# A change to a kernel

A Trainium2 kernel in raw Bass. Each change is traced through the code before it is run; then its result is given, and at the end why.

## The inputs

From the reference program:

~~~python
kernel_name = 'mk_xattn_ffn_d4_seqx_r8_94c0ba'
~~~

The reference program's inputs, by name, type and shape:

~~~text
x: float32 [32, 64, 128]
ctx_1024: float32 [32, 64, 128]
L0_xattn_ln1_g: float32 [128]
L0_xattn_ln1_b: float32 [128]
L0_xattn_ln2_g: float32 [128]
L0_xattn_ln2_b: float32 [128]
L0_xattn_Wq: float32 [128, 1024]
L0_xattn_Wkv: float32 [128, 2048]
L0_xattn_Wo: float32 [1024, 128]
L0_ffn_ln_gamma: float32 [128]
L0_ffn_ln_beta: float32 [128]
L0_ffn_fc1_q: int32 [128, 512]
L0_ffn_fc1_scales: float32 [1, 512]
L0_ffn_fc1_bias: float32 [512]
L0_ffn_fc2_q: int32 [512, 128]
L0_ffn_fc2_scales: float32 [4, 128]
L0_ffn_fc2_bias: float32 [128]
L1_xattn_Wq: float32 [128, 128]
L1_xattn_bq: float32 [128]
L1_xattn_Wk: float32 [128, 128]
L1_xattn_bk: float32 [128]
L1_xattn_Wv: float32 [128, 128]
L1_xattn_bv: float32 [128]
L1_xattn_Wo: float32 [128, 128]
L1_xattn_bo: float32 [128]
L1_ffn_w_r1: float32 [128, 32]
L1_ffn_b_r1: float32 [32]
L1_ffn_w_r2: float32 [32, 8]
L1_ffn_b_r2: float32 [8]
L1_ffn_w_h1: float32 [128, 32]
L1_ffn_b_h1: float32 [32]
L1_ffn_w_h2: float32 [32, 1]
L1_ffn_b_h2: float32 [1]
L1_ffn_expert_w1: float32 [8, 256, 64]
L1_ffn_expert_b1: float32 [8, 64]
L1_ffn_expert_w2: float32 [8, 64, 384]
L1_ffn_expert_b2: float32 [8, 384]
L1_ffn_w_s1: float32 [256, 64]
L1_ffn_b_s1: float32 [64]
L1_ffn_w_s2: float32 [64, 384]
L1_ffn_b_s2: float32 [384]
L1_ffn_shared_weight: float32 []
L1_ffn_w_f1: float32 [128, 256]
L1_ffn_b_f1: float32 [256]
L1_ffn_w_f2: float32 [256, 128]
L1_ffn_b_f2: float32 [128]
L1_ffn_integration_weight: float32 [128]
L1_ffn_mu: float32 [128]
L2_xattn_Wq: float32 [128, 128]
L2_xattn_bq: float32 [128]
L2_xattn_Wk: float32 [128, 128]
L2_xattn_bk: float32 [128]
L2_xattn_Wv: float32 [128, 128]
L2_xattn_bv: float32 [128]
L2_xattn_Wo: float32 [128, 128]
L2_xattn_bo: float32 [128]
L2_ffn_W_in: float32 [128, 512]
L2_ffn_b_in: float32 [512]
L2_ffn_W_out: float32 [512, 128]
L2_ffn_b_out: float32 [128]
L3_xattn_Wq: float32 [128, 128]
L3_xattn_bq: float32 [128]
L3_xattn_Wk: float32 [128, 128]
L3_xattn_bk: float32 [128]
L3_xattn_Wv: float32 [128, 128]
L3_xattn_bv: float32 [128]
L3_xattn_Wo: float32 [128, 128]
L3_xattn_bo: float32 [128]
L3_ffn_gate_w: float32 [8, 128]
L3_ffn_weight: float32 [8, 128, 128]
~~~

## The kernel

This version passes the check below. Parts that the changes do not touch are left out, as marked.

~~~python
from contextlib import ExitStack
import numpy as np
import concourse.bass as bass
from concourse import mybir
F32 = mybir.dt.float32
BF16 = mybir.dt.bfloat16
I32 = mybir.dt.int32
U32 = mybir.dt.uint32
ALU = mybir.AluOpType
ACT = mybir.ActivationFunctionType
AX = mybir.AxisListType
B, S, D = 32, 64, 128
P = 128
TILES = B * S // P
# ... lines 15 to 18 left out
H2 = 16
DH2 = D // H2
# ... lines 21 to 23 left out
E, HE = 8, 64
# ... lines 25 to 28 left out
    def __init__(self, n, pair=None):
        self.n, self.pair = n, pair
    def __sub__(self, k):
        return At(self.n - k, self.pair)
    def times(self, a, b=0):
        v = a * self.n + b
        return v if self.pair is None else self.pair * (2 * a) + v
    def valid(self, tiles):
        return 0 <= self.n < tiles
# ... lines 38 to 40 left out
    def plan(self, order, tiles, last):
        fills = Fills({job: b if isinstance(b, tuple) else (b, b) for job, b, _ in order})
        for step in range(tiles + last):
            for job, _, lag in order:
                if 0 <= step - lag < tiles:
                    k = fills.banks[job][(step - lag) % 2]
                    fills.at[job, step - lag] = self.count[k]
                    self.count[k] += 1
        fills.per_pair = [sum((b[0] == k) + (b[1] == k) for b in fills.banks.values()) for k in range(BANKS)]
        return fills
# ... lines 51 to 57 left out
        fills.per_pair = [self.count[k] - start[k] for k in range(BANKS)]
# ... lines 59 to 61 left out
class Fills:
    def __init__(self, banks):
        self.at, self.banks, self.per_pair = {}, banks, None
    def bank(self, job, t):
        return self.banks[job][t.n % 2]
    def before(self, job, t, more=0):
        v = self.at[job, t.n] + more
        return v if t.pair is None else t.pair * self.per_pair[self.bank(job, t)] + v
def run_steps(engine, tiles, last, body):
    lead = last + last % 2
    for n in range(lead):
        body(At(n))
    if tiles > lead:
        with engine.Fori(0, (tiles - lead) // 2) as pair:
            body(At(lead, pair))
            body(At(lead + 1, pair))
    for n in range(max(tiles, lead), tiles + last):
        body(At(n))
# ... lines 80 to 100 left out
CONST, NCONST = pack([("ident", P), ("two", HE), ("head", H2), ("half", 2), ("iota", E), ("m1", P),
                      ("m2", S), ("m3", S), ("sel", EC * P), ("selw", 2 * P)])
def build(nc, A, out, stop=99):
    banks = Banks()
    ctx = ExitStack()
    with ctx:
# ... lines 107 to 124 left out
        const = sb("const", [P, NCONST])
# ... lines 126 to 137 left out
        def mat(table, at, name):
            s, n = at[name]
            return table[:, s:s + n]
        ident = mat(const, CONST, "ident")
# ... lines 142 to 162 left out
        yln = sb("yln", [P, 2, NORMS, D])
# ... lines 164 to 176 left out
        def ps(k, n=512, m=0):
            return psum[:, k, m:m + n]
        full = [sem(f"bank_full{k}") for k in range(BANKS)]
        free = [sem(f"bank_free{k}") for k in range(BANKS)]
        def fill(pe, plan, job, t):
            pe.wait_ge(free[plan.bank(job, t)], plan.before(job, t, 1))
        def filled(eng, plan, job, t):
            eng.wait_ge(full[plan.bank(job, t)], plan.before(job, t, 1))
        def stored(eng, plan, job, t):
            eng.wait_ge(free[plan.bank(job, t)], plan.before(job, t, 2))
        pe_parts, act_parts, dve_parts, pool_parts, sp_parts = [], [], [], [], []
# ... lines 188 to 217 left out
        def pool_setup(pool):
            for k in range(BANKS):
                pool.memset(epsv[:, 0:1] if k % 2 == 0 else epsv[:, 1:2], EPS if k % 2 == 0 else -0.5) \
                    .then_inc(free[k], 1) if k < 2 else pool.sem_inc(free[k], 1)
# ... lines 222 to 251 left out
        def dve_setup(dve):
            have(dve, "const")
            nc.vector.tensor_copy(identb[:, :], ident)
            nc.vector.tensor_copy(m1b[:, :], mat(const, CONST, "m1"))
            for n in range(2):
                m = nc.vector.tensor_copy(m23b[:, n, :].rearrange("p (h k) -> p h k", k=S),
                                          mat(const, CONST, f"m{n + 2}").unsqueeze(1).to_broadcast((P, 8, S)))
            m.then_inc(consts_ready, 1)
            nc.vector.tensor_copy(selb[:, :, :], mat(const, CONST, "sel")[0:96, :])
# ... lines 261 to 266 left out
            nc.vector.tensor_scalar(f0hb[:, :], mat(rows, ROWS, "f0_b2"), 0.5, None, ALU.mult).then_inc(f0_int, 1)
            dve.wait_ge(f0_int, 2)
            nc.vector.scalar_tensor_tensor(out=f0w1[:, :], in0=f0w1[:, :], scalar=-128.0, in1=mat(rows, ROWS, "f0_s1"),
                                           op0=ALU.add, op1=ALU.mult).then_inc(f0w_ready, 1)
            nc.vector.tensor_scalar(f0w2[:, :, :], f0w2[:, :, :], -128.0, 0.5, ALU.add, ALU.mult).then_inc(f0_int, 1)
            dve.wait_ge(f0_int, 4)
            nc.vector.tensor_tensor(f0w2[:, :, :].rearrange("p c d -> p (c d)"), f0w2[:, :, :].rearrange("p c d -> p (c d)"),
                                    mat(rows, ROWS, "f0_s2"), ALU.mult).then_inc(f0w_ready, 1)
        def dve_setup2(dve):
# ... lines 276 to 281 left out
            nc.vector.tensor_scalar(dv("hba"), vec("b_s2", 0), 0.5, None, ALU.mult)
            nc.vector.tensor_scalar(dv("hbg"), vec("b_s2", 2), 0.5, None, ALU.mult)
            nc.vector.tensor_scalar(dv("hbh2"), vec("b_h2"), 0.5, None, ALU.mult)
            nc.vector.tensor_scalar(dv("hiw"), vec("iw"), 0.5, None, ALU.mult)
            dve.wait_ge(sw_tanh, 1)
            nc.vector.tensor_scalar(dv("omsw"), dv("tanh"), -0.5, 0.5, ALU.mult, ALU.add)
            nc.vector.tensor_scalar(dv("sw"), dv("tanh"), 0.5, 0.5, ALU.mult, ALU.add).then_inc(f1_derived_ready, 1)
            dve.wait_ge(loaded_be2, 48)
            link(nc.vector.tensor_copy(be2p[:, 0, :], be2[:, :]))
            link(nc.vector.tensor_tensor(be2[:, :], be2[:, :], be2p[:, 0, :], ALU.subtract))
            link(nc.vector.tensor_copy(be2p[:, 1, :], be2[:, :]))
            link(nc.vector.tensor_tensor(be2[:, :], be2[:, :], be2p[:, 1, :], ALU.subtract))
# ... lines 294 to 297 left out
        pe_parts.append(pe_setup)
        act_parts.append(act_setup)
        dve_parts.append(dve_setup)
        dve_parts.append(dve_setup2)
        pool_parts.append(pool_setup)
        class Norm:
# ... lines 304 to 317 left out
            def root(self, pool, t, base):
                u, n = t.n % 2, t.times(1, base + 1)
                pool.wait_ge(self.var_done, n)
                pool.tensor_tensor(ve[:, u, self.i:self.i + 1], mv[:, u, self.i, 1:2], epsv[:, 0:1], ALU.add) \
# ... lines 322 to 325 left out
            def apply(self, dve, src, t, base):
                u, n = t.n % 2, t.times(1, base + 1)
                dve.wait_ge(self.rstd_done, n)
                nc.vector.tensor_scalar(yln[:, u, self.i, :], src, mv[:, u, self.i, 0:1], rstd[:, u, self.i:self.i + 1],
                                        ALU.subtract, ALU.mult).then_inc(self.y_ready, 1)
        def carry(eng, name):
            eng.sem_inc(sem(f"{name}_carried"), 1)
# ... lines 333 to 339 left out
        def cols(table, t, n=P):
            return table[:, t.n * n:(t.n + 1) * n] if t.pair is None else table[:, bass.ds(t.times(n), n)]
        def xt(t):
            return cols(x_tok, t)
        class Tail:
            def __init__(self, plan, bias, double=False, affine=None, ready=None):
# ... lines 346 to 351 left out
                self.biasbase = 0 if self.prev is None else self.prev.biasbase + len(self.prev.bias) * TILES
                tails.append(self)
            def add(self, dve, t, job="out", scale=None):
                k = self.plan.bank(job, t)
                filled(dve, self.plan, job, t)
                if self.prev is not None and self.prev.bias:
                    n = len(self.prev.bias)
                    dve.wait_ge(bias_added, t.times(n, self.prev.biasbase + n))
                if scale is None:
                    nc.vector.tensor_tensor(xt(t), xt(t), ps(k, P), ALU.add).then_inc(free[k], 1)
                else:
                    nc.vector.scalar_tensor_tensor(out=xt(t), in0=ps(k, P), scalar=scale, in1=xt(t),
                                                   op0=ALU.mult, op1=ALU.add).then_inc(free[k], 1)
                stored(dve, self.plan, job, t)
                if not self.last:
                    normA.stats(dve, xt(t), t, self.base)
            last = False
# ... lines 369 to 376 stand in the diff
                normA.apply(dve, xt(t), t, self.base)
            def add_bias(self, pool, t):
                n = len(self.bias)
                if n:
                    pool.wait_ge(normA.y_ready, t.times(1, self.base + 1))
                for k, b in enumerate(self.bias):
                    b = yln[:, t.n % 2, 0, :] if isinstance(b, str) else b
                    if k:
                        pool.wait_ge(bias_added, t.times(n, self.biasbase + k))
                    carry(pool, "pool")
                    pool.tensor_tensor(xt(t), xt(t), b, ALU.add).then_inc(bias_added, 1)
            def stats2(self, dve, t):
                dve.wait_ge(normA.y_ready, t.times(1, self.base + 1))
# ... lines 390 to 392 left out
            def apply2(self, dve, t):
                self.turned(dve, t)
                normB.apply(dve, yln[:, t.n % 2, 0, :], t, self.base2)
            def turn(self, pe, t):
                norm, base = (normB, self.base2) if self.double else (normA, self.base)
                k = self.plan.bank("lnt", t)
                fill(pe, self.plan, "lnt", t)
                pe.wait_ge(norm.y_ready, t.times(1, base + 1))
                nc.tensor.transpose(ps(k, P), yln[:, t.n % 2, norm.i, :], ident).then_inc(full[k], 1)
            def store(self, act, t):
                k = self.plan.bank("lnt", t)
                filled(act, self.plan, "lnt", t)
# ... lines 405 to 410 left out
                if self.ready is not None:
                    stored(act, self.plan, "lnt", t)
                    act.sem_inc(self.ready, 1)
        def lnT_of(eng, tail, t):
            if tail.ready is not None:
                eng.wait_ge(tail.ready, t.times(1, 1))
            else:
                stored(eng, tail.plan, "lnt", t)
        a0 = banks.plan([("s0a", 0, 3), ("s0b", 1, 3), ("s1a", 2, 3), ("s1b", 3, 3), ("out", 4, 4),
                         ("q0", 5, 2), ("q1", 6, 2), ("q2", 7, 2), ("q3", 4, 2), ("key", 5, 2),
                         ("lat", 7, 1), ("lnt", 6, 6),
# ... lines 422 to 438 left out
        def a0_pe(pe, step):
            t = step - 3
            if t.valid(TILES):
                u = t.n % 2
                for b in range(2):
                    for half in range(2):
                        job = f"s{b}{'ab'[half]}"
                        fill(pe, a0, job, t)
                        if b == 0 and half == 0:
                            for c in range(4):
                                stored(pe, a0, f"q{c}", t)
                        for j in range(4):
                            h = 8 * half + 2 * j
# ... lines 452 to 455 left out
            if t.valid(TILES):
                u = t.n % 2
                fill(pe, a0, "out", t)
# ... lines 459 to 464 left out
            if t.valid(TILES):
                u = t.n % 2
                stored(pe, a0, "lat", t)
                for c in range(4):
                    fill(pe, a0, f"q{c}", t)
                    for j in range(4):
                        m = nc.tensor.matmul(ps(a0.bank(f"q{c}", t), P, j * P), sclA[:, 4 * c + j, :], kvT[:, u, :, S:P],
                                             start=True, stop=True)
                    m.then_inc(full[a0.bank(f"q{c}", t)], 1)
                fill(pe, a0, "key", t)
                for b in range(2):
                    m = nc.tensor.transpose(ps(a0.bank("key", t), P, b * P), kvT[:, u, b, :], ident)
                m.then_inc(full[a0.bank("key", t)], 1)
            t = step - 1
            if t.valid(TILES):
                u = t.n % 2
                fill(pe, a0, "lat", t)
                pe.wait_ge(normC.y_ready, t.times(1, 1))
                nc.tensor.transpose(ps(a0.bank("lat", t), P), yln[:, u, normC.i, :], ident)
                pe.wait_ge(norm02.y_ready, t.times(1, 1))
                nc.tensor.transpose(ps(a0.bank("lat", t), P, P), yln[:, u, norm02.i, :], ident).then_inc(full[a0.bank("lat", t)], 1)
# ... lines 486 to 489 left out
            if t.valid(TILES):
                u = t.n % 2
                for b in range(2):
                    for half in range(2):
                        job = f"t{b}{'ab'[half]}"
                        fill(pe, a0, job, t)
                        pe.wait_ge(a0_probs, t.times(4, 2 * b + half + 1))
# ... lines 497 to 550 left out
        def a0_dve(dve, step):
            t = step - 3
            if t.valid(TILES):
                for b in range(2):
                    filled(dve, a0, f"s{b}a", t)
                    filled(dve, a0, f"s{b}b", t)
                    nc.vector.tensor_reduce(negmax0[:, b, :], psum[:, 2 * b:2 * b + 2, :].rearrange("p a (g k) -> p (a g) k", g=4),
                                            AX.X, ALU.max, negate=True).then_inc(a0_max, 1)
# ... lines 559 to 571 left out
            if t.valid(TILES):
                stored(dve, a0, "s0a", t)
                stored(dve, a0, "s0b", t)
                nc.vector.reciprocal(rsum0[:, 0, :], sum0[:, 0, :]).then_inc(a0_rsum, 1)
# ... lines 576 to 579 left out
            if t.valid(TILES):
                stored(dve, a0, "s1a", t)
                stored(dve, a0, "s1b", t)
                nc.vector.reciprocal(rsum0[:, 1, :], sum0[:, 1, :]).then_inc(a0_rsum, 1)
# ... lines 584 to 608 left out
        def a0_pool(pool, step):
# ... lines 610 to 619 left out
            for b in range(2):
                t = step - 3
                if t.valid(TILES):
                    pool.wait_ge(a0_rsum, t.times(2, b + 1))
                    for half in range(2):
                        g = slice(4 * half, 4 * half + 4)
                        pool.tensor_tensor(p0[:, b, g, :], e0[:, b, g, :], rsum0[:, b, g].unsqueeze(2).to_broadcast((P, 4, P)),
                                           ALU.mult).then_inc(a0_probs, 1)
# ... lines 628 to 701 left out
        def wgt(n, w):
            return mat(wa, WA, f"a{n}{w}")
        def a1_pe(pe, step):
# ... lines 705 to 719 left out
            if t.valid(TILES):
# ... lines 721 to 723 left out
                nc.tensor.matmul(ps(k, D), y1[:, u, :], wgt(1, "o"), start=True, stop=True).then_inc(full[k], 1)
            t = step
            if t.valid(TILES):
# ... lines 727 to 734 left out
                nc.tensor.matmul(ps(k, P), wgt(1, "q"), cols(lnT, t), start=True, stop=True).then_inc(full[k], 1)
                k = a1.bank("v", t)
                fill(pe, a1, "v", t)
                nc.tensor.matmul(ps(k, P), ctile[:, u, :], wgt(1, "v"), start=True, stop=True).then_inc(full[k], 1)
# ... lines 739 to 742 left out
            if t.valid(TILES):
# ... lines 744 to 746 left out
                nc.tensor.transpose(ps(k, P), p1[:, u, :], ident).then_inc(full[k], 1)
# ... lines 748 to 770 left out
        def a1_dve(dve, step):
            t = step - 1
            if t.valid(TILES):
                u, k = t.n % 2, a1.bank("s", t)
                filled(dve, a1, "s", t)
                nc.vector.tensor_reduce(sm1[:, u, 0:1], ps(k, P), AX.X, ALU.max, negate=True).then_inc(a1_max, 1)
            t = step - 2
            if t.valid(TILES):
                u, k = t.n % 2, a1.bank("att", t)
                filled(dve, a1, "att", t)
                nc.vector.scalar_tensor_tensor(out=y1[:, u, :], in0=ps(k, P), scalar=vec("a1_bv"), in1=cols(lnT, t),
                                               op0=ALU.add, op1=ALU.add).then_inc(free[k], 1)
# ... lines 783 to 788 left out
            if t.valid(TILES):
                u = t.n % 2
                stored(dve, a1, "s", t)
                nc.vector.reciprocal(sm1[:, u, 2:3], sm1[:, u, 1:2]).then_inc(a1_rsum, 1)
                dve.wait_ge(a1_rsum, t.times(1, 1))
                nc.vector.tensor_scalar(p1[:, u, :], e1[:, u, :], sm1[:, u, 2:3], None, ALU.mult).then_inc(a1_probs, 1)
# ... lines 795 to 863 left out
        def s1(name):
# ... lines 865 to 873 left out
        def tiles_ready(eng, tail, t):
            eng.wait_ge(free[tail.plan.banks["lnt"][0]], t.times(TC, tail.plan.at["lnt", 0] + TC + 1))
        def w1(name, a=0, b=None, rows_=P):
            s0, n = W1F[name]
# ... lines 878 to 946 left out
                                m = nc.tensor.matmul(ps(k), w1("e2", c * 384 + p * D, c * 384 + (p + 1) * D), f1_Hm[:, n, s, c, :],
                                                     start=False, stop=c == EC - 1)
# ... lines 949 to 1025 left out
        def f1_dve(dve, x, t, chain):
# ... lines 1027 to 1032 left out
            if x == "L":
# ... lines 1034 to 1043 left out
                nc.vector.tensor_tensor(f1_d[:, n, :], f1_m8[:, n, :, 1], f1_m8[:, n, :, 0], ALU.subtract).then_inc(f1_gap[n], 1)
# ... lines 1045 to 1054 left out
                for s, sign in ((0, -0.5), (1, 0.5)):
                    nc.vector.tensor_scalar(f1_w[:, n, :, s], f1_th[:, n, :], sign, 0.5, ALU.mult, ALU.add).then_inc(f1_weights[n], 1)
            if x[0] == "M":
                for s in range(2):
                    for c in range(EC):
# ... lines 1060 to 1063 left out
                        nc.vector.tensor_tensor(f1_Hm[:, n, s, c, :], f1_H[:, n, c, :], ps(k), ALU.mult).then_inc(free[k], 1)
            if x[0] == "C":
# ... lines 1066 to 1069 left out
                nc.vector.tensor_scalar(f1_N[n], f1_X[:, n, :], -1.0, vec("mu"), ALU.mult, ALU.add).then_inc(f1_err[n], 1)
# ... lines 1071 to 1076 left out
                if it:
                    v = f1_V[:, n, :].unsqueeze(1).to_broadcast((P, 3, C1))
                    link(nc.vector.scalar_tensor_tensor(out=f1_ta[n], in0=f1_ta[n], scalar=1.0, in1=v, op0=ALU.add, op1=ALU.mult))
# ... lines 1080 to 1082 left out
                if it:
                    link(nc.vector.scalar_tensor_tensor(out=f1_lb[:, n, :, :], in0=f1_ta[n], scalar=0.5, in1=f1_lb[:, n, :, :],
                                                        op0=ALU.mult, op1=ALU.add))
                link(nc.vector.tensor_tensor(f1_lb[:, n, :, :], f1_lb[:, n, :, :], f1_cw[:, n, :, :], ALU.mult))
                link(nc.vector.scalar_tensor_tensor(out=f1_tg[:, n, :, :], in0=f1_tg[:, n, :, :], scalar=1.0, in1=f1_lb[:, n, :, :],
                                                    op0=ALU.add, op1=ALU.mult))
                link(nc.vector.tensor_tensor(f1_tg[:, n, 0, :], f1_tg[:, n, 0, :], f1_tg[:, n, 1, :], ALU.add))
                link(nc.vector.tensor_tensor(f1_tg[:, n, 0, :], f1_tg[:, n, 0, :], f1_tg[:, n, 2, :], ALU.add))
                nc.vector.scalar_tensor_tensor(out=f1_N[n], in0=f1_tg[:, n, 0, :], scalar=0.05, in1=f1_X[:, n, :],
                                               op0=ALU.mult, op1=ALU.add).then_inc(f1_xnext[n], 1)
                if it == 0:
                    link(nc.vector.tensor_tensor(f1_V[:, n, :], f1_lb[:, n, 0, :], f1_lb[:, n, 1, :], ALU.add))
                    nc.vector.tensor_tensor(f1_V[:, n, :], f1_V[:, n, :], f1_lb[:, n, 2, :], ALU.add).then_inc(f1_v[n], 1)
            if x[0] == "G":
# ... lines 1097 to 1100 left out
                nc.vector.tensor_scalar(f1_lb[:, n, 1, :], ps(k), vec("b_f2"), dv("hiw"), ALU.add, ALU.mult).then_inc(free[k], 1)
                stored(dve, f1, f"f2{it}", t)
                stored(dve, f1, f"ha{it}", t)
                link(nc.vector.scalar_tensor_tensor(out=f1_lb[:, n, 1, :], in0=f1_lb[:, n, 0, :], scalar=1.0, in1=f1_lb[:, n, 1, :],
                                                    op0=ALU.add, op1=ALU.mult))
                nc.vector.tensor_tensor(f1_X[:, n, :], f1_X[:, n, :], f1_lb[:, n, 1, :], ALU.add).then_inc(f1_x[n], 1)
            if x == "Z":
                k = f1.bank("xo", t)
                filled(dve, f1, "xo", t)
                nc.vector.tensor_tensor(cols(x_tok, t, C1), cols(x_tok, t, C1), ps(k), ALU.add).then_inc(free[k], 1)
        def f1_pool(pool, x, t):
            n = t.n
            if x == "X":
                tiles_ready(pool, tail_a1, t)
                pool.tensor_copy(f1_X[:, n, :], cols(lnT, t, C1)).then_inc(f1_xin[n], 1)
            if x[0] == "C":
# ... lines 1117 to 1119 left out
                err = f1_N[n].unsqueeze(1).to_broadcast((P, 3, C1))
                pool.tensor_tensor(f1_lb[:, n, :, :], f1_lb[:, n, :, :], err, ALU.mult).then_inc(f1_betaerr[n], 1)
            if x == "Z":
                filled(pool, f1, "xo", t)
        def f1_run(engine, stage):
            with engine.Fori(0, PAIRS) as pair:
                chain = [0]
                for x, n in STAGES:
                    stage(x, At(n, pair), chain)
                assert chain[0] in (0, CHAIN), chain
        n1 = banks.plan([("lnt", 7, 1)], TILES, 1)
        tail_f1 = Tail(n1, [mat(rows, ROWS, "a2_bo")])
        def n1_dve(dve, step):
            t = step
            if t.valid(TILES):
# ... lines 1135 to 1137 left out
                tail_f1.apply(dve, t)
# ... lines 1139 to 1143 left out
        def f1_dve_setup(dve):
            dve.wait_ge(f1_derived_ready, 1)
            nc.vector.memset(f1_oh, 0.0)
            for n in range(2):
                nc.vector.tensor_scalar(f1_cw[:, n, 0, :], f1_cw[:, n, 0, :], 0.0, dv("sw"), ALU.mult, ALU.add)
# ... lines 1149 to 1151 left out
        pe_parts.append(f1_pe_first)
        pe_parts.append(lambda e: f1_run(e, lambda x, t, c: f1_pe(e, x, t)))
        act_parts.append(lambda e: e.wait_ge(f1_derived_ready, 1))
        act_parts.append(lambda e: e.preload_act_table(ACT.Gelu))
        act_parts.append(lambda e: f1_run(e, lambda x, t, c: f1_act(e, x, t)))
        dve_parts.append(f1_dve_setup)
        dve_parts.append(lambda e: f1_run(e, lambda x, t, c: f1_dve(e, x, t, c)))
        pool_parts.append(lambda e: f1_run(e, lambda x, t, c: f1_pool(e, x, t)))
        pe_parts.append(lambda e: run_steps(e, TILES, 1, lambda s: (s - 1).valid(TILES) and tail_f1.turn(e, s - 1)))
        act_parts.append(lambda e: run_steps(e, TILES, 1, lambda s: (s - 1).valid(TILES) and tail_f1.store(e, s - 1)))
        dve_parts.append(lambda e: run_steps(e, TILES, 1, lambda s: n1_dve(e, s)))
        pool_parts.append(lambda e: run_steps(e, TILES, 1, lambda s: n1_pool(e, s)))
        def f1_over(eng):
            for n in range(2):
                k = f1.banks["xo"][n]
                eng.wait_ge(free[k], f1.at["xo", n] + (PAIRS - 1) * f1.per_pair[k] + 2)
# ... lines 1168 to 1172 left out
        PAIR2 = H2 // 2
        used["n"] = 0
        qm = carve(2 * 2 * H2 * S).rearrange("p (u b h q) -> p u b h q", u=2, b=2, h=H2)
        Vx = carve(2 * 2 * D).rearrange("p (u b d) -> p u b d", u=2, b=2)
        q2 = carve(2 * P).rearrange("p (u q) -> p u q", u=2)
        kT2 = carve(2 * P).rearrange("p (u k) -> p u k", u=2)
        vT2 = carve(2 * 2 * P).rearrange("p (u b r k) -> p u b r k", u=2, b=2, r=2)
        e2 = carve(2 * 2 * PAIR2 * S).rearrange("p (u b g k) -> p u b g k", u=2, b=2, g=PAIR2)
        pT2 = carve(2 * 4 * P).rearrange("p (b j q) -> p b j q", b=2, j=4)
        o2 = carve(2 * 2 * D).rearrange("p (u b d) -> p u b d", u=2, b=2)
        oT2 = carve(P)
        max2 = carve(2 * PAIR2).rearrange("p (b g) -> p b g", b=2)
        sum2 = carve(2 * PAIR2).rearrange("p (b g) -> p b g", b=2)
# ... lines 1186 to 1193 stand in the diff
            def on_pe(pe, step):
                t = step - 4
                if t.valid(TILES):
                    k = a.bank("av", t)
                    fill(pe, a, "av", t)
                    stored(pe, a, "vt", t)
                    for b in range(2):
                        stored(pe, a, f"t{b}", t)
                        for j in range(4):
# ... lines 1203 to 1208 stand in the diff
                        k = a.bank(f"t{b}", t)
                        fill(pe, a, f"t{b}", t)
                        pe.wait_ge(exped, t.times(2, b + 1))
                        for j in range(4):
                            m = nc.tensor.transpose(ps(k, P, j * P), e2[:, t.n % 2, b, 2 * j:2 * j + 2, :].rearrange("p g k -> p (g k)"), ident)
                        m.then_inc(full[k], 1)
                t = step - 2
                if t.valid(TILES):
                    u = t.n % 2
                    for b in range(2):
                        k = a.bank(f"s{b}", t)
                        fill(pe, a, f"s{b}", t)
                        nc.tensor.matmul(ps(k), identb[:, :], m23b[:, n - 2, :], start=True, stop=False)
                        if b == 0:
                            pe.wait_ge(spread, t.times(1, 1))
                        for g in range(PAIR2):
# ... lines 1225 to 1236 stand in the diff
                    fill(pe, a, "cb", t)
# ... lines 1238 to 1250 stand in the diff
                    k = a.bank("qkv", t)
                    if t.n == 0:
                        have(pe, "cT")
                    fill(pe, a, "qkv", t)
                    nc.tensor.matmul(ps(k, P, P), wgt(n, "k"), cols(cT, t), start=True, stop=True)
# ... lines 1256 to 1262 stand in the diff
                t = step - 3
                if t.valid(TILES):
                    for b in range(2):
                        k = a.bank(f"t{b}", t)
                        filled(act, a, f"t{b}", t)
                        nc.scalar.activation(pT2[:, b, :, :], ps(k), ACT.Copy).then_inc(free[k], 1)
                t = step - 2
                if t.valid(TILES):
                    for b in range(2):
                        stored(act, a, f"s{b}", t)
                        nc.scalar.activation(e2[:, t.n % 2, b, :, :], e2[:, t.n % 2, b, :, :], ACT.Exp).then_inc(exped, 1)
                t = step - 5
                if t.valid(TILES):
                    k = a.bank("cb", t)
                    filled(act, a, "cb", t)
                    nc.scalar.activation(oT2, ps(k, P), ACT.Copy).then_inc(free[k], 1)
                t = step
                if t.valid(TILES):
                    u, k = t.n % 2, a.bank("qkv", t)
                    filled(act, a, "qkv", t)
                    nc.scalar.activation(q2[:, u, :], ps(k, P), ACT.Identity, bias=bqs[:, n - 1:n], scale=DH2 ** -0.5)
                    nc.scalar.activation(kT2[:, u, :], ps(k, P, P), ACT.Identity, bias=vec(f"a{n}_bk"))
# ... lines 1285 to 1338 stand in the diff
                    filled(dve, a, "vt", t)
                    if t.n == 0:
                        dve.wait_ge(cleared, 1)
                    for r in range(2):
                        rows_ = slice(r * S, (r + 1) * S)
# ... lines 1344 to 1352 stand in the diff
                    u = t.n % 2
                    stored(pool, a, "qkv", t)
                    if t.n >= 2:
                        filled(pool, a, "s1", t - 2)
                    pool.tensor_tensor(qm[:, u, :, :, :], q2[:, u, :].rearrange("p (b q) -> p b q", b=2).unsqueeze(2).to_broadcast((P, 2, H2, S)),
                                       mat(const, CONST, "head").unsqueeze(1).unsqueeze(3).to_broadcast((P, 2, H2, S)), ALU.mult) \
                        .then_inc(spread, 1)
                t = step - 6
                if t.valid(TILES):
                    tail.root(pool, t)
                    tail.add_bias(pool, t)
            def pool_clear(pool):
                if n == 2:
# ... lines 1366 to 1377 stand in the diff
        used["n"] = 0
        hid2 = carve(FC * B * S).rearrange("p (c t) -> p c t", c=FC)
        hq2 = carve(2 * FC * P).rearrange("p (u c t) -> p u c t", u=2, c=FC)
        hr2 = carve(2 * FC * P).rearrange("p (u c t) -> p u c t", u=2, c=FC)
        win2 = carve(F0)
        win2t = carve(F0).rearrange("p (c k) -> p c k", c=FC)
        wout2 = carve(F0).rearrange("p (c d) -> p c d", c=FC)
        small, n_small = pack([("win_inv", FC), ("win_scale", FC), ("wout_inv", FC), ("wout_scale", FC), ("gelu", FC),
                               ("x_max", 1), ("x_all", 1), ("x_scale", 1), ("x_inv", 1),
                               ("h_maxes", FC * CHUNKS), ("h_max", 1), ("h_all", 1), ("h_scale", 1), ("h_inv", 1)])
        small2 = sb("small2", [P, n_small])
        def sm(name, i=0, n=None):
            s0, w = small[name]
            return small2[:, s0 + i:s0 + (w if n is None else i + n)]
        f2s = banks.plan([("xmax", 1, 0), ("xall", 2, 0), ("wt", 0, 0)], 1, 0)
        f2h = banks.plan([(f"h{i}{c}", 4 * (i % 2) + c, 0) for i in range(CHUNKS) for c in range(FC)]
                         + [("hmax", 0, 0), ("hall", 1, 0)], 1, 0)
        f2 = banks.plan([("out", (2, 3), 1), ("lnt", 7, 2)], TILES, 2)
        tail_f2 = Tail(f2, [mat(rows, ROWS, "a3_bo")])
# ... lines 1397 to 1399 left out
        ones_row = mat(const, CONST, "selw")[0:1, 0:P]
        def f2_dve_first(dve):
# ... lines 1402 to 1406 left out
            def top(name, plan, job, done):
                k = plan.bank(job, T0)
                filled(dve, plan, job, T0)
                nc.vector.tensor_reduce(sm(name)[0:1, :], psum[0:1, k, 0:P], AX.X, ALU.max).then_inc(done, 1)
                dve.wait_ge(done, 1)
                dve.sem_inc(free[k], 1)
            def scale_of(name, plan, job):
# ... lines 1414 to 1416 left out
                dve.sem_inc(free[k], 1)
                link(nc.vector.reciprocal(sm(f"{name}_scale"), sm(f"{name}_all")))
                link(nc.vector.tensor_scalar(sm(f"{name}_scale"), sm(f"{name}_scale"), 32767.0, None, ALU.mult))
                link(nc.vector.tensor_scalar(sm(f"{name}_inv"), sm(f"{name}_all"), 1.0 / 32767.0, None, ALU.mult))
            have(dve, "w2f")
            for name, w, inv, scale in (("in", win2t, "win_inv", "win_scale"), ("out", wout2, "wout_inv", "wout_scale")):
                raw = mat(w2f, W2F, name).rearrange("p (c k) -> p c k", c=FC)
                link(nc.vector.tensor_reduce(sm(inv), raw, AX.X, ALU.max, apply_absolute_value=True))
                link(nc.vector.tensor_scalar(sm(inv), sm(inv), 1e-8, None, ALU.max))
                link(nc.vector.reciprocal(sm(scale), sm(inv)))
                link(nc.vector.tensor_scalar(sm(scale), sm(scale), 127.0, None, ALU.mult))
                link(nc.vector.tensor_scalar(sm(inv), sm(inv), 1.0 / 127.0, None, ALU.mult))
                link(nc.vector.tensor_tensor(w, raw, sm(scale).unsqueeze(2).to_broadcast((P, FC, D)), ALU.mult))
                link(nc.vector.tensor_scalar(w, w, MAGIC, None, ALU.add))
                m = nc.vector.tensor_scalar(w, w, MAGIC, 127.0, ALU.subtract, ALU.min)
# ... lines 1432 to 1435 left out
            nc.vector.tensor_tensor(wout2, wout2, sm("wout_inv").unsqueeze(2).to_broadcast((P, FC, D)), ALU.mult).then_inc(f2_wout, 1)
            stored(dve, tail_a2.plan, "lnt", At(TILES - 1))
            nc.vector.tensor_reduce(sm("x_max"), lnT[:, :], AX.X, ALU.max, apply_absolute_value=True).then_inc(f2_xmax, 1)
            top("x_max", f2s, "xmax", f2_xtop)
            scale_of("x", f2s, "xall")
            for i in range(CHUNKS):
                x = lnT[:, i * C1:(i + 1) * C1]
                link(nc.vector.tensor_scalar(x, x, sm("x_scale"), MAGIC, ALU.mult, ALU.add))
                nc.vector.tensor_scalar(x, x, MAGIC, 32767.0, ALU.subtract, ALU.min).then_inc(f2_xq, 1)
            nc.vector.tensor_scalar(sm("gelu"), sm("win_inv"), sm("x_inv"), None, ALU.mult).then_inc(f2_gelu, 1)
            for i in range(CHUNKS):
                for c in range(FC):
                    stored(dve, f2h, f"h{i}{c}", T0)
                m = nc.vector.tensor_reduce(sm("h_maxes", FC * i, FC), hid2[:, :, i * C1:(i + 1) * C1], AX.X, ALU.max,
                                            apply_absolute_value=True)
            link(m)
            nc.vector.tensor_reduce(sm("h_max"), sm("h_maxes"), AX.X, ALU.max).then_inc(f2_hmax, 1)
            top("h_max", f2h, "hmax", f2_htop)
            scale_of("h", f2h, "hall")
            dve.sem_inc(f2_hscale, 1)
        def f2_pe_first(pe):
            def all_largest(name, plan, own, top, job, job_all):
                pe.wait_ge(own, 1)
                fill(pe, plan, job, T0)
                nc.tensor.transpose(psum[0:1, plan.bank(job, T0), 0:P], sm(name), ident).then_inc(full[plan.bank(job, T0)], 1)
                pe.wait_ge(top, 1)
                fill(pe, plan, job_all, T0)
# ... lines 1463 to 1466 left out
            fill(pe, f2s, "wt", T0)
            for c in range(FC):
                m = nc.tensor.transpose(ps(0, P, c * P), win2t[:, c, :], ident)
            m.then_inc(full[0], 1)
            stored(pe, f2s, "wt", T0)
            for i in range(CHUNKS):
                pe.wait_ge(f2_xq, i + 1)
                for c in range(FC):
                    k = f2h.bank(f"h{i}{c}", T0)
                    fill(pe, f2h, f"h{i}{c}", T0)
# ... lines 1477 to 1490 left out
        def f2_pe(pe, step):
            t = step - 1
            if t.valid(TILES):
                k = f2.bank("out", t)
                fill(pe, f2, "out", t)
# ... lines 1496 to 1502 left out
        def f2_act(act, step):
            t = step
            if t.valid(TILES):
# ... lines 1506 to 1508 left out
                act.sem_inc(sem("act_carried"), 1)
# ... lines 1510 to 1513 left out
        def f2_dve(dve, step):
            t = step
            if t.valid(TILES):
# ... lines 1517 to 1519 left out
                nc.vector.tensor_scalar(hq2[:, t.n % 2, :, :], hr2[:, t.n % 2, :, :], MAGIC, 32767.0, ALU.subtract, ALU.min).then_inc(f2_hq, 1)
# ... lines 1521 to 1547 left out
        f3_step, f3_gap, f3_exp, f3_xs, f3_scaled, f3_half, f3_summed, f3_added = (
            sem(f"f3_{x}") for x in ("step", "gap", "exp", "xs", "scaled", "half", "summed", "added"))
# ... lines 1550 to 1559 left out
        def f3_dve_first(dve):
# ... lines 1561 to 1571 left out
            nc.vector.tensor_tensor(gap3, m3[:, :, 1], m3[:, :, 0], ALU.subtract).then_inc(f3_gap, 1)
# ... lines 1573 to 1594 left out
        def f3_act(act, step):
            t = step
            if t.valid(TILES):
                if t.n >= 2:
                    filled(act, f3, "pb", t - 2)
                act.sem_inc(sem("act_carried"), 1)
                nc.scalar.activation(xs3[:, t.n % 2, :], cols(lnT, t), ACT.Copy).then_inc(f3_xs, 1)
        def f3_dve(dve, step):
            t = step - 1
            if t.valid(TILES):
# ... lines 1605 to 1610 left out
                nc.vector.tensor_tensor(prod3[:, u, :, :], psum[:, 2 * u:2 * u + 2, :].rearrange("p a (e d) -> p (a e) d", d=D),
                                        w.unsqueeze(2).to_broadcast((P, E, D)), ALU.mult).then_inc(f3_scaled, 1)
                dve.wait_ge(f3_scaled, t.times(1, 1))
                dve.sem_inc(free[f3.bank("pa", t)], 1)
                dve.sem_inc(free[f3.bank("pb", t)], 1)
            t = step - 3
            if t.valid(TILES):
                dve.wait_ge(f3_summed, t.times(1, 1))
                nc.vector.tensor_tensor(xt(t), xt(t), y3[:, t.n % 2, :], ALU.add).then_inc(f3_added, 1)
        def f3_pool(pool, step):
            t = step - 2
            if t.valid(TILES):
# ... lines 1623 to 1625 left out
                pool.tensor_tensor(p[:, 0:512], p[:, 0:512], p[:, 512:1024], ALU.add).then_inc(f3_half, 1)
                pool.wait_ge(f3_half, t.times(2, 1))
                pool.tensor_tensor(p[:, 0:256], p[:, 0:256], p[:, 256:512], ALU.add).then_inc(f3_half, 1)
# ... lines 1629 to 1631 left out
                pool.tensor_tensor(y3[:, u, :], p[:, 0:128], p[:, 128:256], ALU.add).then_inc(f3_summed, 1)
# ... lines 1633 to 1681 left out
def _constants():
# ... lines 1683 to 1691 left out
    return _columns(CONST, NCONST, {
        "ident": np.eye(P), "two": (p[:, None] % S == np.arange(S)[None, :]), "head": (p[:, None] // DH2 == np.arange(H2)[None, :]),
        "half": (p[:, None] // S == np.arange(2)[None, :]), "iota": np.tile(np.arange(E), (P, 1)),
# ... lines 1695 to 1746 left out
~~~

## The check

Each version is built for the chip and then run in the instruction-level simulator with its race detector on. The run must end, and the outputs must be finite and agree with the reference within bounds. A version can fail by a data race, a semaphore race, a deadlock, NaN or inf, wrong values, a read of memory that it has not written, or a refusal by the build. The simulator fills memory that was never written with NaN and refuses most reads of bytes that still belong to an earlier tile.

## Change 1, to the kernel above

~~~diff
--- before.py
+++ after.py
@@ -369,8 +369,11 @@
             def root(self, pool, t):
                 normA.root(pool, t, self.base)
             def turned(self, dve, t):
+                k = self.plan.bank("lnt", t)
                 if t.n >= 2:
                     filled(dve, self.plan, "lnt", t - 2)
+                elif t.pair is not None:
+                    dve.wait_ge(full[k], self.plan.before("lnt", t, 1 - self.plan.per_pair[k]))
             def apply(self, dve, t):
                 if not self.double:
                     self.turned(dve, t)
@@ -1186,8 +1189,8 @@
         rsum2 = carve(2 * PAIR2).rearrange("p (b g) -> p b g", b=2)
         rsm2 = carve(2 * PAIR2 * 2).rearrange("p (g r) -> p g r", r=2)
         def attention(n, before, bias):
-            a = banks.plan([("av", 4, 4), ("t0", 2, 3), ("t1", 3, 3), ("s0", 0, 2), ("s1", 1, 2), ("out", 6, 6),
-                            ("cb", 5, 5), ("vt", 5, 2), ("qkv", 6, 0), ("lnt", 7, 7)], TILES, 7)
+            a = banks.plan([("av", 4, 4), ("vt", 5, 2), ("out", 6, 6), ("t0", 2, 3), ("t1", 3, 3), ("s0", 0, 2), ("s1", 1, 2),
+                            ("cb", 5, 5), ("qkv", 6, 0), ("lnt", 7, 8)], TILES, 8)
             tail = Tail(a, bias)
             cleared, spread, maxed, exped, summed, inverted, masked, scaled = (
                 sem(f"a{n}_{x}") for x in ("cleared", "spread", "max", "exp", "sum", "rsum", "masked", "scaled"))
@@ -1203,6 +1206,19 @@
                             m = nc.tensor.matmul(ps(k, 32, b * D + j * 32), pT2[:, b, j, :], Vx[:, t.n % 2, b, j * 32:(j + 1) * 32],
                                                  start=True, stop=True)
                     m.then_inc(full[k], 1)
+                t = step - 2
+                if t.valid(TILES):
+                    k = a.bank("vt", t)
+                    fill(pe, a, "vt", t)
+                    for b in range(2):
+                        m = nc.tensor.transpose(ps(k, D, b * D), vT2[:, t.n % 2, b, :, :].rearrange("p r k -> p (r k)"), ident)
+                    m.then_inc(full[k], 1)
+                t = step - 6
+                if t.valid(TILES):
+                    k = a.bank("out", t)
+                    fill(pe, a, "out", t)
+                    stored(pe, a, "cb", t)
+                    nc.tensor.matmul(ps(k, D), oT2, wgt(n, "o"), start=True, stop=True).then_inc(full[k], 1)
                 t = step - 3
                 if t.valid(TILES):
                     for b in range(2):
@@ -1225,12 +1241,6 @@
                             m = nc.tensor.matmul(ps(k, S, g * S), qm[:, u, b, 2 * g:2 * g + 2, :].rearrange("p h q -> p (h q)"),
                                                  kT2[:, u, b * S:(b + 1) * S], start=False, stop=g == PAIR2 - 1)
                         m.then_inc(full[k], 1)
-                t = step - 6
-                if t.valid(TILES):
-                    k = a.bank("out", t)
-                    fill(pe, a, "out", t)
-                    stored(pe, a, "cb", t)
-                    nc.tensor.matmul(ps(k, D), oT2, wgt(n, "o"), start=True, stop=True).then_inc(full[k], 1)
                 t = step - 5
                 if t.valid(TILES):
                     k = a.bank("cb", t)
@@ -1238,13 +1248,6 @@
                     pe.wait_ge(scaled, t.times(1, 1))
                     for b in range(2):
                         m = nc.tensor.matmul(ps(k, S, b * S), o2[:, t.n % 2, b, :], mat(const, CONST, "two"), start=True, stop=True)
-                    m.then_inc(full[k], 1)
-                t = step - 2
-                if t.valid(TILES):
-                    k = a.bank("vt", t)
-                    fill(pe, a, "vt", t)
-                    for b in range(2):
-                        m = nc.tensor.transpose(ps(k, D, b * D), vT2[:, t.n % 2, b, :, :].rearrange("p r k -> p (r k)"), ident)
                     m.then_inc(full[k], 1)
                 t = step
                 if t.valid(TILES):
@@ -1256,7 +1259,7 @@
                     nc.tensor.matmul(ps(k, P, 2 * P), wgt(n, "v"), cols(cT, t), start=True, stop=True)
                     lnT_of(pe, before, t)
                     nc.tensor.matmul(ps(k, P), wgt(n, "q"), cols(lnT, t), start=True, stop=True).then_inc(full[k], 1)
-                t = step - 7
+                t = step - 8
                 if t.valid(TILES):
                     tail.turn(pe, t)
             def on_act(act, step):
@@ -1285,54 +1288,13 @@
                     nc.scalar.activation(vT2[:, u, :, :, :],
                                          ps(k, P, 2 * P).rearrange("p (b k) -> p b k", b=2).unsqueeze(2).to_broadcast((P, 2, 2, S)),
                                          ACT.Identity, bias=vec(f"a{n}_bv")).then_inc(free[k], 1)
-                t = step - 7
+                t = step - 8
                 if t.valid(TILES):
                     tail.store(act, t)
             def on_dve(dve, step):
-                t = step - 3
-                if t.valid(TILES):
-                    dve.wait_ge(exped, t.times(2, 2))
-                    nc.vector.tensor_reduce(sum2, e2[:, t.n % 2, :, :, :], AX.X, ALU.add).then_inc(summed, 1)
-                t = step - 2
-                if t.valid(TILES):
-                    for b in range(2):
-                        k = a.bank(f"s{b}", t)
-                        filled(dve, a, f"s{b}", t)
-                        nc.vector.tensor_reduce(max2[:, b, :], ps(k).rearrange("p (g k) -> p g k", g=PAIR2), AX.X, ALU.max).then_inc(maxed, 1)
-                t = step - 3
-                if t.valid(TILES):
-                    dve.wait_ge(summed, t.times(1, 1))
-                    nc.vector.reciprocal(rsum2, sum2).then_inc(inverted, 1)
-                t = step - 2
-                if t.valid(TILES):
-                    for b in range(2):
-                        k = a.bank(f"s{b}", t)
-                        dve.wait_ge(maxed, t.times(2, b + 1))
-                        nc.vector.tensor_tensor(e2[:, t.n % 2, b, :, :], ps(k).rearrange("p (g k) -> p g k", g=PAIR2),
-                                                max2[:, b, :].unsqueeze(2).to_broadcast((P, PAIR2, S)), ALU.subtract) \
-                            .then_inc(free[k], 1)
-                t = step - 4
-                if t.valid(TILES):
-                    k = a.bank("av", t)
-                    filled(dve, a, "av", t)
-                    dve.wait_ge(masked, t.times(1, 1))
-                    nc.vector.tensor_tensor(o2[:, t.n % 2, :, :].rearrange("p b (h d) -> p (b h) d", d=DH2),
-                                            ps(k, 2 * D).rearrange("p (h d) -> p h d", d=DH2),
-                                            rsm2.rearrange("p g r -> p (g r)").unsqueeze(2).to_broadcast((P, 2 * H2, DH2)), ALU.mult) \
-                        .then_inc(free[k], 1)
-                t = step - 6
-                if t.valid(TILES):
-                    tail.add(dve, t)
-                t = step - 4
-                if t.valid(TILES):
-                    stored(dve, a, "av", t)
-                    dve.sem_inc(scaled, 1)
-                t = step - 3
-                if t.valid(TILES):
-                    dve.wait_ge(inverted, t.times(1, 1))
-                    nc.vector.tensor_tensor(rsm2, rsum2.rearrange("p b g -> p (b g)").unsqueeze(2).to_broadcast((P, 2 * PAIR2, 2)),
-                                            mat(const, CONST, "half").unsqueeze(1).to_broadcast((P, 2 * PAIR2, 2)), ALU.mult) \
-                        .then_inc(masked, 1)
+                t = step - 7
+                if t.valid(TILES):
+                    tail.apply(dve, t)
                 t = step - 2
                 if t.valid(TILES):
                     k = a.bank("vt", t)
@@ -1344,9 +1306,50 @@
                         m = nc.vector.tensor_copy(Vx[rows_, t.n % 2, :, :].rearrange("p b (j c) -> p b j c", c=32)[:, :, :, r * 16:(r + 1) * 16],
                                                   ps(k, 2 * D)[rows_, :].rearrange("p (b j c) -> p b j c", b=2, c=32)[:, :, :, r * 16:(r + 1) * 16])
                     m.then_inc(free[k], 1)
+                t = step - 3
+                if t.valid(TILES):
+                    dve.wait_ge(exped, t.times(2, 2))
+                    nc.vector.tensor_reduce(sum2, e2[:, t.n % 2, :, :, :], AX.X, ALU.add).then_inc(summed, 1)
+                t = step - 2
+                if t.valid(TILES):
+                    for b in range(2):
+                        k = a.bank(f"s{b}", t)
+                        filled(dve, a, f"s{b}", t)
+                        nc.vector.tensor_reduce(max2[:, b, :], ps(k).rearrange("p (g k) -> p g k", g=PAIR2), AX.X, ALU.max).then_inc(maxed, 1)
+                t = step - 3
+                if t.valid(TILES):
+                    dve.wait_ge(summed, t.times(1, 1))
+                    nc.vector.reciprocal(rsum2, sum2).then_inc(inverted, 1)
+                t = step - 2
+                if t.valid(TILES):
+                    for b in range(2):
+                        k = a.bank(f"s{b}", t)
+                        dve.wait_ge(maxed, t.times(2, b + 1))
+                        nc.vector.tensor_tensor(e2[:, t.n % 2, b, :, :], ps(k).rearrange("p (g k) -> p g k", g=PAIR2),
+                                                max2[:, b, :].unsqueeze(2).to_broadcast((P, PAIR2, S)), ALU.subtract) \
+                            .then_inc(free[k], 1)
+                t = step - 4
+                if t.valid(TILES):
+                    k = a.bank("av", t)
+                    filled(dve, a, "av", t)
+                    dve.wait_ge(masked, t.times(1, 1))
+                    nc.vector.tensor_tensor(o2[:, t.n % 2, :, :].rearrange("p b (h d) -> p (b h) d", d=DH2),
+                                            ps(k, 2 * D).rearrange("p (h d) -> p h d", d=DH2),
+                                            rsm2.rearrange("p g r -> p (g r)").unsqueeze(2).to_broadcast((P, 2 * H2, DH2)), ALU.mult) \
+                        .then_inc(free[k], 1)
                 t = step - 6
                 if t.valid(TILES):
-                    tail.apply(dve, t)
+                    tail.add(dve, t)
+                t = step - 4
+                if t.valid(TILES):
+                    stored(dve, a, "av", t)
+                    dve.sem_inc(scaled, 1)
+                t = step - 3
+                if t.valid(TILES):
+                    dve.wait_ge(inverted, t.times(1, 1))
+                    nc.vector.tensor_tensor(rsm2, rsum2.rearrange("p b g -> p (b g)").unsqueeze(2).to_broadcast((P, 2 * PAIR2, 2)),
+                                            mat(const, CONST, "half").unsqueeze(1).to_broadcast((P, 2 * PAIR2, 2)), ALU.mult) \
+                        .then_inc(masked, 1)
             def on_pool(pool, step):
                 t = step
                 if t.valid(TILES):
@@ -1366,12 +1369,12 @@
                     f1_over(pool)
                 pool.memset(Vx.rearrange("p u b d -> p (u b d)"), 0.0).then_inc(cleared, 1)
                 pool.wait_ge(cleared, 1)
-            pe_parts.append(lambda e: run_steps(e, TILES, 7, lambda s: on_pe(e, s)))
+            pe_parts.append(lambda e: run_steps(e, TILES, 8, lambda s: on_pe(e, s)))
             act_parts.append(lambda e: e.preload_act_table(ACT.Exp))
-            act_parts.append(lambda e: run_steps(e, TILES, 7, lambda s: on_act(e, s)))
-            dve_parts.append(lambda e: run_steps(e, TILES, 7, lambda s: on_dve(e, s)))
+            act_parts.append(lambda e: run_steps(e, TILES, 8, lambda s: on_act(e, s)))
+            dve_parts.append(lambda e: run_steps(e, TILES, 8, lambda s: on_dve(e, s)))
             pool_parts.append(pool_clear)
-            pool_parts.append(lambda e: run_steps(e, TILES, 7, lambda s: on_pool(e, s)))
+            pool_parts.append(lambda e: run_steps(e, TILES, 8, lambda s: on_pool(e, s)))
             return tail
         tail_a2 = attention(2, tail_f1, [mat(rows, ROWS, "f2_bo")])
         CHUNKS = B * S // C1
~~~

### Trace

1. Hunks in order.
 - `turned` gains a wait on `full[k]` when `t.n < 2` inside the pair loop.
 - The `attention` plan puts vt (bank 5) and out (bank 6) after av. lnt (bank 7) goes from lag 7 to 8.
 - In `on_pe`, vt (step-2) and out (step-6) move up behind av, and turn moves to step-8.
 - In `on_act`, store moves to step-8.
 - In `on_dve`, apply comes first at step-7. The vt copy into Vx comes second, and the rest keeps its order.
 - The `run_steps` calls take 8 instead of 7.

2. Does plan order equal PE issue order in each bank? PE now issues av(s-4), vt(s-2), out(s-6), t(s-3), s(s-2), cb(s-5), qkv(s), turn(s-8). The plan lists av, vt, out, t0, t1, s0, s1, cb, qkv, lnt. Bank 5 is vt then cb, and bank 6 is out then qkv. The counts in `at` therefore name the right fills.

3. Loop counts. `lead = last + last % 2` is 8 for both 7 and 8. Steps 0..7 are unrolled, 8..15 form four pairs, and the tail is now 16..23.
 - Bank 5: vt starts at step 2 and cb at step 5, so `per_pair` is 4. `stored(pe, a, "vt", t)` uses At(4,pair), filled in step 6. From there to vt 6 the bank sees cb, vt, cb, vt, which is 4.
 - `stored(pe, a, "cb", t)` uses At(2,pair), filled in step 7. The next two steps again add 4.
 - Bank 6 holds out and qkv from step 6. Bank 7 holds only lnt, 2 per pair, starting in step 8.
 - All references in the loop are linear, and the tail uses At(16) and up without a pair.

4. `turned`. In attention, apply at step-7 gives At(1,pair) and At(2,pair) in the loop. Without the new branch, At(1,pair) would skip its wait on every later trip. With b as bank 7's count before the plan, `at["lnt",1]` is b+1. The wait is for b+1+1-2+2·pair = b+2·pair.
 - Pair 0 (tile 1): b, already met, with no predecessor in this plan.
 - Pair 1 (tile 3): b+2, which is tile 1's transpose.
 - Pair 3 (tile 7): b+6, which is tile 5's.
 - At(2,pair) waits through `t - 2` = At(0,pair), b+1+2·pair.
 - In the tail, At(9) waits for lnt 7.
 So yln[:, u] is not overwritten before PE has read it.

5. The same method serves the other tails. Could its value be unreachable or negative there? In a0, going by the printed entries alone, bank 6 holds q1 (lag 2) and lnt (lag 6), so on these `per_pair` would be 4. At step 7, counting only these, q1 has filled tiles 0..5 and lnt tile 0, so `at["lnt",1]` would be 7. The wait would then be 7+1-4 = 4 on pair 0, met by q1's tile 3 in PE step 5. On later pairs it is tile t-2's lnt fill. The a0 call itself is left out, but for n = 1 or 0 the value is positive and names an earlier fill. In f2, bank 7 holds only lnt, so the formula is as in step 4.

6. vt moved ahead on PE: is vT2 written? `fill(pe, a, "vt", t)` waits only on bank 5.
 - Early, PE step 1's `fill(pe, a, "qkv", t)` for tile 1 waits until bank 6 is freed for tile 0. That increment rides on the ACT write of vT2. PE step 2's vt(0) comes later.
 - From step 7 on, out in the preceding step waits for an earlier qkv. In step 15 out 9 waits for qkv 14, so vt 14 in step 16 is covered. In step 16 out 10 waits for qkv 15, so vt 15 in step 17 is covered.
 - In reverse, ACT overwrites vT2 for tile s only after `filled(act, a, "qkv", t)`. PE issues vt(s-2) before that qkv. The Trainium skill's TensorE page says matmuls start and complete in program order, so that closes it.

7. Bank 5 reuse and a possible cycle. vt(s-2) waits for cb(s-6), freed by ACT in step s-1. cb(s-5) now waits for vt(s-2), freed by DVE's copy in the same step s. That copy is second on DVE, after apply(s-7).
 - Does apply need anything from later PE work? It waits for `rstd_done` of tile s-7, from pool step s-1, and for lnt(s-9), from PE step s-1.
 - The copy waits for PE vt(s-2), which PE issues before cb. No cycle arises. Because `fill` waits for the previous reader, PE does not write bank 5 during DVE's or ACT's read.

8. Out and oT2. out(s-6) waits `stored(pe, a, "cb", t)`, ACT's copy in step s-1. ACT's next oT2 write waits for cb(s-5), issued after out(s-6). DVE's add(s-6) waits for out, now earlier on PE. qkv(s) waits for that add. DVE before add waits on PE only through av, vt and s, all ahead of cb and qkv.

9. Pool against the later apply. In pool step s, `tail.add_bias` waits for y_ready of tile s-6, now produced in DVE step s+1. DVE reaches that apply first in its step s+1. It needs root(s-6), which pool issues before add_bias, and lnt(s-8) from PE step s. DVE step s needs spread only for tile s-2, from pool step s-2. Pool's stall therefore ends. At s = 21, root(15) is followed by apply(15) in DVE step 22 and turn(15) in PE step 23.

10. Remaining buffers.
 - mv and rstd parity: stats(s-6) follows apply(s-8) by a step, and root(s-6) waits `var_done` from that stats. The stats lines are left out; their own operands are unchanged.
 - Vx: DVE's copy of tile s-2 waits for vt(s-2), which follows av(s-4) on PE, the reader of the same parity.
 - yln at entry: tile 0's apply in step 7 has no `turned` wait. DVE has already waited for vt(0) in step 2, issued after all of n1's transposes.
 - o2: av(s-4) on PE follows cb(s-6), and DVE waits for av before writing.
 - rsm2: `stored(dve, a, "av", t)` still stands before the masked write.
 - e2: DVE's subtract for s-2 waits for PE's s fill, which follows t(s-3) and so t(s-4).
 - lnT: turn(s-8) follows qkv(s-8) by eight steps.

11. Forecast. No shape, operand or allocation changes, so a build refusal is unlikely. The riskiest new access is apply's write of yln at tile 1+2·pair, closed by `self.plan.before("lnt", t, 1 - self.plan.per_pair[k])`. Next is vt's early read of vT2, closed by the bank 6 fills. The expected result is a pass; what remains uncertain lies in the left-out callers of `turned`.

Verdict before the run: it passes the check (chance of passing: 90 in 100).

### Result

The version passed the check.

## Why change 1 passed

A near version failed with a data race:

~~~text
RaceCondition: Single-core race (core 0)
WRITE(yln) without proper synchronization with prior op READ(yln) which is PE instruction #2298, but this WRITE is only synchronized with PE instructions through #2297.
Prior Instruction I-2546 :  PE Matmult wait:S[norm_y]>=R[PE_tmp_2543] out=[dt.float32@psum_set+3584:[[4096, 128], [1, 128]]] in=[dt.float32@const_set:[[1242, 128], [1, 128]], dt.float32@yln_set+640:[[1280, 128], [1, 128]]] start_tensor_calc=True stop_tensor_calc=True is_transpose=True tile_size=(128, 128) tile_position=(0, 0)  update:S[bank_full7]++1
[cut]
~~~

From that version to this one:

~~~diff
--- before.py
+++ after.py
@@ -370,6 +370,9 @@
                 normA.root(pool, t, self.base)
             def turned(self, dve, t):
+                k = self.plan.bank("lnt", t)
                 if t.n >= 2:
                     filled(dve, self.plan, "lnt", t - 2)
+                elif t.pair is not None:
+                    dve.wait_ge(full[k], self.plan.before("lnt", t, 1 - self.plan.per_pair[k]))
             def apply(self, dve, t):
                 if not self.double:
~~~

The easiest place to break was `tail.apply` at `t = step - 7`. Both `last` 7 and `last` 8 give `lead` 8, so the loop opens on At(8, pair) and apply first receives At(1, pair). `if t.n >= 2:` tests only the printed 1, so every trip would skip the wait for the transpose that read the same `yln` half. In the earlier passing kernel apply stood at step - 6 and received At(2, pair) and At(3, pair), so `filled(dve, self.plan, "lnt", t - 2)` always ran.

The added `elif t.pair is not None:` waits for b + 2·pair, where b is the bank's count before the plan. On pair 1, tile 3, that is b + 2: tile 1's transpose.

Without these lines the run reported a WRITE(yln) against a PE read. The read is a transpose updating `bank_full7`, from `yln_set+640` with row 1280: the second half, norm 0, hence an odd tile. The write was synchronized through #2297 while the read is #2298. The message does not name the writer; it is likely `normA.apply` in `attention`.

The deciding rule, from the code: a half of `yln` may be rewritten only after PE has read it. The message shows the checker enforcing that.

On a chip. No chip run of this version is shown, and a pass in the simulator leaves that open.

The trace in hindsight. The forecast was right. Step 4 decided it: it named At(1, pair) as the skipping case and recounted the wait as b + 2·pair, which holds.

Step 8 is false in "DVE before add waits on PE only through av, vt and s": apply(s-7) now stands before add and also waits for lnt(s-9), issued in PE step s-1. That too precedes cb(s-5) and qkv(s), so no cycle follows.

Step 5's `per_pair` of 4 and value 4 for bank 6 rest on a plan whose later entries are left out, and on an unprinted call. The pass settles, for the checker, its doubt about the other callers of `turned`. Step 10's note on stats also rests partly on left-out lines.

To carry over. When a lag changes in a software-pipelined loop whose index splits into a fixed part and a loop register, recheck each guard such as `t.n >= 2` with the fixed part the loop body now receives, since a first-trip exemption can become one on every trip.
